# A change to a kernel

A Trainium2 kernel in raw Bass for eight cores. Each change is traced through the code before it is run; then its result is given, and at the end why.

## The inputs

From the reference program:

~~~python
kernel_name = 'mk_seq_preln_d1_jaxref_r8_187753'
_drawn_inputs = setup_inputs
def setup_inputs(seed: int=0):
    np.random.seed(seed)
    _w = jnp.asarray
    def _L0_attn_setup():
        import jax, jax.numpy as jnp
        import numpy as np
        N, L, D_IN, H, HD, D_OUT = (4, 256, 128, 16, 64, 128)
        DIM = H * HD
        key = jax.random.key(seed)
        ks = jax.random.split(key, 5)
        s_in = 1.0 / np.sqrt(D_IN)
        s_d = 1.0 / np.sqrt(DIM)
        return {'data': jax.random.normal(ks[0], (N, L, D_IN), jnp.float32), 'W_qkv': jax.random.uniform(ks[1], (D_IN, 3 * DIM), jnp.float32, -s_in, s_in), 'b_qkv': jax.random.uniform(ks[2], (3 * DIM,), jnp.float32, -s_in, s_in), 'W_out': jax.random.uniform(ks[3], (DIM, D_OUT), jnp.float32, -s_d, s_d), 'b_out': jax.random.uniform(ks[4], (D_OUT,), jnp.float32, -s_d, s_d)}
    _L0_attn_in = _L0_attn_setup()
    def _L0_ffn_setup():
        import jax, jax.numpy as jnp
        import numpy as np
        E = 8
        H = 128
        M = 256
        K = 2
        SE = 1
        BSZ, SEQ = (2, 128)
        W_SCALE = 0.02
        key = jax.random.key(seed)
        ks = jax.random.split(key, 9)
        return {'x': jax.random.normal(ks[0], (BSZ, SEQ, H), jnp.float32), 'gate_w': jax.random.normal(ks[1], (E, H), jnp.float32) * W_SCALE, 'beta': jnp.zeros((E,), jnp.float32), 'gate_proj_w': jax.random.normal(ks[2], (E, H, M), jnp.float32) * W_SCALE, 'up_proj_w': jax.random.normal(ks[3], (E, H, M), jnp.float32) * W_SCALE, 'down_proj_w': jax.random.normal(ks[4], (E, M, H), jnp.float32) * W_SCALE, 'shared_gate_w': jax.random.normal(ks[5], (SE, H, M), jnp.float32) * W_SCALE, 'shared_up_w': jax.random.normal(ks[6], (SE, H, M), jnp.float32) * W_SCALE, 'shared_down_w': jax.random.normal(ks[7], (SE, M, H), jnp.float32) * W_SCALE}
    _L0_ffn_in = _L0_ffn_setup()
    _d = {'L0_attn_data': _L0_attn_in['data'], 'L0_attn_W_qkv': _L0_attn_in['W_qkv'], 'L0_attn_b_qkv': _L0_attn_in['b_qkv'], 'L0_attn_W_out': _L0_attn_in['W_out'], 'L0_attn_b_out': _L0_attn_in['b_out'], 'L0_ffn_gate_w': _L0_ffn_in['gate_w'], 'L0_ffn_beta': _L0_ffn_in['beta'], 'L0_ffn_gate_proj_w': _L0_ffn_in['gate_proj_w'], 'L0_ffn_up_proj_w': _L0_ffn_in['up_proj_w'], 'L0_ffn_down_proj_w': _L0_ffn_in['down_proj_w'], 'L0_ffn_shared_gate_w': _L0_ffn_in['shared_gate_w'], 'L0_ffn_shared_up_w': _L0_ffn_in['shared_up_w'], 'L0_ffn_shared_down_w': _L0_ffn_in['shared_down_w']}
    _x0 = _d['L0_attn_data']
    _d['L0_attn_data'] = jax.random.normal(jax.random.fold_in(jax.random.key(seed), 1), (8, 512, 128), dtype=_x0.dtype)
    del _x0
    return _d
def setup_inputs(seed=0):
    import zlib
    import numpy as np
    out = dict(_drawn_inputs(seed))
    spreads = {'L0_ffn_beta': (0.0, 0.8)}
    factors = {'L0_attn_W_qkv': 3.154,
     'L0_attn_b_out': 3.063,
     'L0_ffn_gate_w': 8.0,
     'L0_ffn_gate_proj_w': 8.0,
     'L0_ffn_up_proj_w': 8.0,
     'L0_ffn_down_proj_w': 8.0,
     'L0_ffn_shared_gate_w': 6.906,
     'L0_ffn_shared_up_w': 6.82,
     'L0_ffn_shared_down_w': 6.831}
    for name, (base, spread) in spreads.items():
        noise = np.random.default_rng([zlib.crc32(name.encode()), seed]).standard_normal(out[name].shape)
        drawn = base * np.exp(spread * noise) if base else spread * noise
        out[name] = jnp.asarray(drawn.astype(out[name].dtype))
    for name, factor in factors.items():
        out[name] = (out[name] * factor).astype(out[name].dtype)
    return out
~~~

## The kernel

This version passes the check below. Parts that the changes do not touch are left out, as marked.

~~~python
from contextlib import ExitStack
import numpy as np
import concourse.bacc as bacc
import concourse.mybir as mybir
from concourse.bass_utils import run_bass_kernel_spmd
F32, F32R, F16, U32 = mybir.dt.float32, mybir.dt.float32r, mybir.dt.float16, mybir.dt.uint32
ALU, ACT, AX = mybir.AluOpType, mybir.ActivationFunctionType, mybir.AxisListType
NCORES = 8
P = 128
L = 512
D = 128
HD = 64
NPAIR = 8
DIM = 2 * HD * NPAIR
KT = L // P
NE, M = 8, 256
MT = M // P
NEXP = NE + 1
WE = 2 * M + MT * D
EPS = 1e-5
SCALE = float(HD) ** -0.5
SHIFT = 32.0
VD = 2 * HD + 1
RAW_SLOTS = 5
def build_program():
# ... lines 26 to 30 left out
    wqk_in = given("wqk", (D, NPAIR, 2, P))
    wv_in = given("wv", (D, DIM))
    wo_in = given("wo", (P, NPAIR, D))
    bias_in = given("bias", (P, 3 * NPAIR + 1))
    gate_in = given("gate", (P, 2 * NE))
# ... lines 36 to 38 left out
    with ctx:
        def sb(name, shape, dt):
            return ctx.enter_context(nc.sbuf_tensor(name, shape, dt))
        def sem(name):
            return ctx.enter_context(nc.semaphore(name))
        def sems(names):
            return [sem(n) for n in names.split()]
# ... lines 46 to 50 left out
        xn = sb("xn", [P, KT, D], F32)
        xT = sb("xT", [P, 2, L], F32R)
        xT_hi, xT_lo = xT[:, 0], xT[:, 1]
        yT = sb("yT", [P, L], F32)
        raw = sb("raw", [P, 2 * DIM + DIM + NPAIR * D], F32)
        raw_qk = raw[:, 0:2 * DIM].rearrange("p (r s d) -> p r s d", r=NPAIR, s=2)
        raw_v = raw[:, 2 * DIM:3 * DIM]
        raw_wo = raw[:, 3 * DIM:].rearrange("p (r d) -> p r d", r=NPAIR)
        raw_exp = [raw[:, i * WE:(i + 1) * WE] for i in range(RAW_SLOTS)]
        wqk = sb("wqk_s", [P, NPAIR, 2, 2, P], F32R)
        wv = sb("wv_s", [P, 2, DIM], F32R)
        wo = sb("wo_s", [P, NPAIR, 2, D], F32R)
        w_exp = sb("w_exp", [P, NEXP, 2, WE], F32R)
        qk = sb("qk", [P, 2, 2, 4, L], F32R)
        q1, q2, k1, k2 = (qk[:, :, :, j] for j in range(4))
        nat = sb("nat", [P, 2, 4, L], F32R)
        oT = sb("oT", [P, 2, L], F32R)
        v_hl = sb("v_hl", [P, KT, 2 * NPAIR, VD], F16)
        prob = sb("prob", [P, 2, 2, KT, L], F16)
        e32 = sb("e32", [P, 2, 2 * L], F32)
        k_first = e32[:, 1, 0:L]
        o_sb = sb("o_sb", [P, KT, P], F32)
        m_row = sb("m_row", [KT, 2, P], F32R)
        mx = sb("mx", [P, 2, KT], F32)
        rec = sb("rec", [P, KT], F32)
        ident = sb("ident", [P, P], F32)
        bias = sb("bias_s", [P, 3 * NPAIR + 1], F32)
        eps = sb("eps", [P, 1], F32)
        stats = sb("stats", [P, KT, 6], F32)
        mv = sb("mv", [P, KT, 2], F32)
        logvar = sb("logvar", [P, KT], F32)
        rstd = sb("rstd", [P, KT], F32)
        gate = sb("gate_s", [P, 2 * NE], F32)
        gsp = sb("gsp", [P, 2, NE], F32R)
        iota8 = sb("iota8", [P, NE], F32)
        route = sb("route", [P, 6, KT, NE], F32)
# ... lines 87 to 95 stand in the diff
        prob32 = prob[:, :, :, :, :].rearrange("p a b c d -> p (a b c d)").bitcast(F32)
# ... lines 97 to 104 stand in the diff
        o_bank, x_bank = bank("o_bank"), bank("x_bank")
        quarter = [b[:, s * L:(s + 1) * L] for b in s_bank for s in range(2)]
        qk_bank = (qv_bank, k_bank)
        H = L // 2
        HALF = [slice(j * H, (j + 1) * H) for j in range(2)]
        HT = KT // 2
# ... lines 111 to 117 stand in the diff
        s_v, s_vh, s_vl, s_ones, s_k2 = sems("v_done v_hi v_lo v_ones k2_ones")
        s_q, s_k, s_kf, s_ot, s_y, s_mt = sems("q_done k_done k_first ot_done y_done mt_done")
        s_mm, s_sm, s_pv, s_exp = sems("max_mm scores_done pv_done exp_done")
        s_qh, s_kh, s_oh, s_mr = sems("q_hi k_hi o_hi mrow")
        s_ql, s_kl, s_ol, s_mx, s_on, s_rec, s_ya, s_pl, s_pd = sems("q_lo k_lo o_lo maxed o_norm o_rec y_acc p_lo p_lo_vector")
        s_put = [sems(f"put_even{h} put_odd{h}") for h in range(2)]
# ... lines 124 to 130 stand in the diff
        m_g, m_u, m_silu, m_sc, m_h, m_hh, m_hl, m_pl, m_dn = sems("g_done u_done silu scaled h_done h_hi h_lo h_lo_pool down_done")
        m_end = sem("last_down_done")
        s_o, s_out = sems("out_done out_put")
        PUT = 3 * 16
        def split3(pe, out_ap, sta_hi, sta_lo, mov_hi, mov_lo, start=True, stop=True):
            pe.matmul(out_ap, sta_hi, mov_hi, start=start, stop=False)
            pe.matmul(out_ap, sta_hi, mov_lo, start=False, stop=False)
            return pe.matmul(out_ap, sta_lo, mov_hi, start=False, stop=stop)
        x2_bank = (qv_bank, x_bank)
        xT_bank = (o_bank, quarter[1], quarter[1], o_bank)
        def ln_tiles(g):
            for i in range(HT):
                t = (g % 2) * HT + i
                yield t, (xn[:, t, :] if g < 2 else x2_bank[g % 2][:, i * D:(i + 1) * D])
        def ln_stats(dve, g):
            for t, src in ln_tiles(g):
                dve.bn_stats(stats[:, t, :], src).then_inc(s_stat, 1)
        def ln_aggr(dve, g):
# ... lines 149 to 151 left out
        def ln_rstd(act, g):
            ts = slice((g % 2) * HT, (g % 2 + 1) * HT)
            act.wait_ge(s_mv, HT * (g + 1))
            act.activation(logvar[:, ts], mv[:, ts, 1], ACT.Ln, bias=eps[:, 0:1]).then_inc(s_lv, 1)
            act.wait_ge(s_lv, g + 1)
            act.activation(rstd[:, ts], logvar[:, ts], ACT.Exp, scale=-0.5).then_inc(s_rstd, 1)
        def ln_norm(dve, g):
            dve.wait_ge(s_rstd, g + 1)
            for t, src in ln_tiles(g):
                dve.tensor_scalar(xn[:, t, :], src, mv[:, t, 0:1], rstd[:, t:t + 1],
                                  ALU.subtract, ALU.mult).then_inc(s_xn, 1)
        def ln_transpose(pe, g):
            for i, (t, _) in enumerate(ln_tiles(g)):
                pe.wait_ge(s_xn, HT * g + i + 1)
                last = pe.transpose(xT_bank[g][:, i * P:(i + 1) * P], xn[:, t, :], ident[:, :])
            last.then_inc(s_tr, 1)
        def xT_high(act, g):
            act.wait_ge(s_tr, g + 1)
            act.activation(xT_hi[:, HALF[g % 2]], xT_bank[g][:, 0:H], ACT.Copy).then_inc(s_xh, 1)
        def xT_low(dve, g):
            dve.wait_ge(s_xh, g + 1)
            dve.tensor_tensor(xT_lo[:, HALF[g % 2]], xT_bank[g][:, 0:H],
                              xT_hi[:, HALF[g % 2]].bitcast(F32), ALU.subtract).then_inc(s_xl, 1)
        FIRST, SECOND = 2, 4
# ... lines 176 to 183 stand in the diff
            act.activation(hi, src, ACT.Copy).then_inc(s_whi, 1)
        def weight_lo(eng, n):
            hi, lo, src = w_parts[n]
            eng.wait_ge(s_whi, n + 1)
            eng.tensor_tensor(lo, src, hi.bitcast(F32), ALU.subtract).then_inc(s_wsp, 1)
        def expert_hi(act, n):
            act.wait_ge(s_er[n % RAW_SLOTS], 16 * (n // RAW_SLOTS + 1))
            act.activation(w_exp[:, n, 0], raw_exp[n % RAW_SLOTS], ACT.Copy).then_inc(s_eh, 1)
        def expert_lo(eng, n, part=slice(0, WE)):
            eng.wait_ge(s_eh, n + 1)
            return eng.tensor_tensor(w_exp[:, n, 1, part], raw_exp[n % RAW_SLOTS][:, part],
# ... lines 195 to 201 stand in the diff
        VCHUNKS, VFIRST, VH, VT = 8, 2, 4, 2
        def v_chunk(i):
            heads, tiles = (i // 2) * VH, (i % 2) * VT
            return slice(heads, heads + VH), slice(tiles, tiles + VT)
        def v_bank(i):
            return o_bank if i == 0 else qv_bank
        def v_bank4(i):
            return v_bank(i)[:, :].rearrange("p (t h d) -> p t h d", t=VT, d=HD)
        def v_at(i, part):
            hs, ts = v_chunk(i)
            return v_hl[:, ts, hs, (slice(0, HD), slice(HD + 1, VD))[part]]
        def max_at(u, h, t):
            if u == 0:
                return (quarter, (o_bank, x_bank, quarter[2], quarter[3]))[h][t]
            if u == 1:
                return ((k_bank, x_bank, o_bank, k_bank), (o_bank, x_bank, qv_bank, x_bank))[h][t]
            if u == 2 and h == 0:
                return (k_bank, x_bank)[t % 2]
            return ((k_bank, qv_bank, x_bank, k_bank), (x_bank, qv_bank, k_bank, k_bank) if u < LAST else (qv_bank, k_bank) * 2)[h][t]
        def mt_at(u, h):
            if u == 0:
                return (quarter[0], x_bank)[h][0:HD + 1, :]
            return (x_bank, x_bank if u == 1 else k_bank)[h][0:KT, 0:P]
        def piece(i):
            return i // 2, i % 2
        LOW_VECTOR = [4 * LAST - 1, 4 * LAST, 4 * LAST + 3]
        def wait_low(eng, n):
            if n in LOW_VECTOR:
                eng.wait_ge(s_pd, LOW_VECTOR.index(n) + 1)
            else:
                eng.wait_ge(s_pl, n + 1 - sum(m < n for m in LOW_VECTOR))
        tail_o_bank = (o_bank, k_bank, o_bank, quarter[2])
        tail_ot_bank = (quarter[0], k_bank)
        def keep_warm(pe, bank, times):
            for _ in range(times):
# ... lines 237 to 243 stand in the diff
            cols = slice(hs.start * HD, hs.stop * HD)
            for j in range(VT):
                t = slice((ts.start + j) * P, (ts.start + j + 1) * P)
                last = split3(pe, v_bank(i)[:, j * VH * HD:(j + 1) * VH * HD], xT_hi[:, t], xT_lo[:, t],
                              wv[:, 0, cols], wv[:, 1, cols])
            last.then_inc(s_v, 1)
        def pe_max(pe, u, h, t):
            ts, hs = slice(t * P, (t + 1) * P), slice(h * HD, (h + 1) * HD)
            pe.wait_ge(s_qh, u + 1)
            pe.wait_ge(s_kh, u + 1)
            pe.matmul(max_at(u, h, t)[:, :], nat[hs, u % 2, 0, ts], nat[hs, u % 2, 2, :],
                      start=True, stop=True).then_inc(s_mm, 1)
        def max_out(u, h, t):
            return mx[:, h, t:t + 1] if u > 0 else o_sb[:, t, HD + h:HD + h + 1]
        def pe_mt(pe, u, h):
            pe.wait_ge(s_mx, 8 * u + 4 * h + 4)
            if u > 0:
                pe.transpose(mt_at(u, h), mx[:, h, :], ident[:, :]).then_inc(s_mt, 1)
                return
            for t in range(KT):
                last = pe.transpose(mt_at(u, h)[:, t * P:(t + 1) * P], o_sb[:, t, h:h + HD + 1], ident[:, :])
            last.then_inc(s_mt, 1)
        def pe_scores(pe, u, i):
# ... lines 267 to 270 left out
            R = HD + 1
            tiles, qs = (range(HT * half, HT * (half + 1)), slice(0, L)) if u < LAST else (range(KT), HALF[half])
            for at, t in enumerate(tiles):
                ts = slice(t * P, (t + 1) * P)
# ... lines 275 to 279 left out
        def pe_pv(pe, u, h, qs, bank=o_bank, first=0):
            for q in qs:
                dst = bank[:, (q - first) * (HD + 1):(q - first + 1) * (HD + 1)]
                for t in range(KT):
                    hi = prob[:, 0, h, t, q * P:(q + 1) * P]
                    lo = prob[:, 1, h, t, q * P:(q + 1) * P]
                    v = v_hl[:, t, 2 * u + h, :]
                    pe.matmul(dst, hi, v[:, 0:HD + 1], start=(t == 0), stop=False)
                    pe.matmul(dst[:, 0:HD], hi, v[:, HD + 1:], start=False, stop=False)
                    last = pe.matmul(dst, lo, v[:, 0:HD + 1], start=False, stop=(t == KT - 1))
            return last
        def pe_pv_first(pe, u, h):
            for i in range(2):
                wait_low(pe, 4 * u + 2 * h + i)
            if (u, h) != (LAST - 1, 1):
                wait(pe, s_on, 2 * u + h)
        def ot_bank(u):
            return x_bank if u < LAST - 1 else qv_bank
        def pe_ot(pe, u):
            pe.wait_ge(s_on, 2 * u + 2)
            for t in range(KT):
                last = pe.transpose(ot_bank(u)[:, t * P:(t + 1) * P], o_sb[:, t, :], ident[:, :])
# ... lines 302 to 308 stand in the diff
            pe.wait_ge(s_kl, 2)
            pe.wait_ge(s_mr, 2)
            pe_max(pe, v, 0, 0)
            pe_max(pe, v, 0, 1)
            pe.wait_ge(s_vl, 1)
            pe_max(pe, v, 0, 2)
            pe_scores(pe, u, 2)
            pe.wait_ge(s_mx, g + 1)
            pe_max(pe, v, 0, 3)
            pe.wait_ge(s_mx, g + 3)
            pe_max(pe, v, 1, 0)
            pe_scores(pe, u, 3)
            pe_mt(pe, v, 0)
            pe_qk(pe, u + 2, 1)
            pe.wait_ge(s_mr, 2 * v + 1)
            pe_max(pe, v, 1, 1)
            pe.wait_ge(s_vl, VFIRST)
# ... lines 326 to 335 left out
            pe.wait_ge(s_kl, v + 2)
# ... lines 337 to 349 left out
        def pe_unit(pe, u):
            v, g = u + 1, 8 * (u + 1)
            if u > 1:
                pe_scores(pe, u, 1)
                pe.wait_ge(s_mr, 2 * v)
                if u <= VCHUNKS - VFIRST:
# ... lines 356 to 383 left out
            pe.wait_ge(s_kl, u + 3)
# ... lines 385 to 389 left out
            if VFIRST + u < VCHUNKS:
# ... lines 391 to 424 left out
        def pe_tail_ot(pe, j):
# ... lines 426 to 428 left out
            for i in range(HT):
                last = pe.transpose(tail_ot_bank[j][:, i * P:(i + 1) * P], o_sb[:, j * HT + i, :], ident[:, :])
            last.then_inc(s_ot, 1)
        def pe_tail_x2(pe, j):
            pe.wait_ge(s_oc, j + 1)
            for i in range(HT):
                ts = slice((j * HT + i) * P, (j * HT + i + 1) * P)
                dst = x2_bank[j][:, i * D:(i + 1) * D]
                last = pe.matmul(dst, o_chan[:, ts], raw_wo[:, LAST], start=False, stop=(i == HT - 1))
            last.then_inc(s_x2, 1)
        def pe_tail(pe):
# ... lines 440 to 456 left out
            for t in range(KT):
                pe.matmul(x2_bank[t // HT][:, (t % HT) * D:(t % HT + 1) * D], yT[:, t * P:(t + 1) * P], ident[:, :],
# ... lines 459 to 468 left out
        def act_hi(act, u, s):
# ... lines 470 to 473 left out
            act.activation(nat[:, u % 2, 2 * s], qk_bank[s][:, :], ACT.Identity,
                           bias=bias[:, s * NPAIR + u:s * NPAIR + u + 1]).then_inc((s_qh, s_kh)[s], 1)
        def act_vh(act, i):
            act.wait_ge(s_v, i + 1)
# ... lines 478 to 494 left out
        def p_low(eng, u, i):
            eng.wait_ge(s_exp, 4 * u + i + 1)
            lows = s_pd if 4 * u + i in LOW_VECTOR else s_pl
            eng.tensor_tensor(prob_at(u, i, 1), by_tile(u, e32[:, i % 2, :]), prob_at(u, i, 0), ALU.subtract).then_inc(lows, 1)
        def act_oh(act, u):
            act.wait_ge(s_ot, u + 1)
            wait(act, s_y, u)
            act.activation(oT[:, 0], ot_bank(u)[:, :], ACT.Identity,
                           bias=bias[:, 2 * NPAIR + u:2 * NPAIR + u + 1]).then_inc(s_oh, 1)
        def act_oc(act, j):
            act.wait_ge(s_ot, LAST + j + 1)
            act.wait_ge(s_el, RAW_SLOTS)
            act.activation(o_chan[:, HALF[j]], tail_ot_bank[j][:, 0:H], ACT.Identity,
                           bias=bias[:, 2 * NPAIR + LAST:2 * NPAIR + LAST + 1]).then_inc(s_oc, 1)
        def dve_ol(dve, u):
            dve.wait_ge(s_oh, u + 1)
            dve.scalar_tensor_tensor(out=oT[:, 1], in0=ot_bank(u)[:, :], scalar=bias[:, 2 * NPAIR + u:2 * NPAIR + u + 1],
                                     in1=oT[:, 0].bitcast(F32), op0=ALU.add, op1=ALU.subtract).then_inc(s_ol, 1)
        def dve_lo(dve, u, s):
            dve.wait_ge((s_qh, s_kh)[s], u + 1)
            dve.scalar_tensor_tensor(out=nat[:, u % 2, 2 * s + 1], in0=qk_bank[s][:, :],
                                     scalar=bias[:, s * NPAIR + u:s * NPAIR + u + 1],
                                     in1=nat[:, u % 2, 2 * s].bitcast(F32), op0=ALU.add,
                                     op1=ALU.subtract).then_inc((s_ql, s_kl)[s], 1)
        def dve_vl(dve, i):
            dve.wait_ge(s_vh, i + 1)
            dve.tensor_tensor(v_at(i, 1), v_bank4(i), v_at(i, 0), ALU.subtract).then_inc(s_vl, 1)
# ... lines 522 to 526 left out
        def dve_mr(dve, u, h):
            dve.wait_ge(s_mt, 2 * u + h + 1)
            wait(dve, s_mp[h], 16 * (u - 1))
            row, src = (m_row[:, h, :], mt_at(u, h)) if u > 0 else (q2[HD:HD + 1, 0, h], mt_at(u, h)[HD:HD + 1, :])
            dve.tensor_scalar(row, src, -1.0, SHIFT, ALU.mult, ALU.add).then_inc(s_mr, 1)
        def dve_norm(dve, u, h, src, ts, n):
            dve.wait_ge(s_pv, n + 1)
            wait(dve, s_on, n)
            o3 = src.rearrange("p (q d) -> p q d", d=HD + 1)
            tiles = ts.stop - ts.start
            dve.reciprocal(rec[:, ts].unsqueeze(2), o3[:, :, HD:HD + 1]).then_inc(s_rec, 1)
            dve.wait_ge(s_rec, n + 1)
            wait(dve, s_ot, u)
            dve.tensor_tensor(o_sb[:, ts, h * HD:(h + 1) * HD], o3[:, :, 0:HD],
                              rec[:, ts].unsqueeze(2).to_broadcast([P, tiles, HD]), ALU.mult).then_inc(s_on, 1)
        def dve_norm_head(dve, u, h, bank=o_bank):
            dve_norm(dve, u, h, bank[:, 0:KT * (HD + 1)], slice(0, KT), 2 * u + h)
        def dve_ya(dve, u):
            dve.wait_ge(s_y, u + 1)
            if u == 0:
                dve.wait_ge(s_xt, 16)
                dve.scalar_tensor_tensor(out=yT[:, :], in0=x_bank[:, :], scalar=bias[:, 3 * NPAIR:], in1=yT[:, :],
                                         op0=ALU.add, op1=ALU.add).then_inc(s_ya, 1)
                return
            dve.wait_ge(s_ya, u)
            dve.tensor_tensor(yT[:, :], x_bank[:, :], yT[:, :], ALU.add).then_inc(s_ya, 1)
        def dve_unit_first(dve):
# ... lines 554 to 561 left out
            dve_lo(dve, u + 2, 1)
            dve_mr(dve, v, 1)
            dve_lo(dve, u + 2, 0)
            dve_norm_head(dve, u, 0)
        def dve_unit(dve, u):
# ... lines 567 to 575 left out
            if nxt2:
                for s in range(2):
                    dve_lo(dve, u + 2, s)
# ... lines 579 to 589 left out
            if VFIRST + u < VCHUNKS:
                dve_vl(dve, VFIRST + u)
        def dve_tail_norm(dve, h, j):
            dve_norm(dve, LAST, h, tail_o_bank[2 * h + j][:, 0:HT * (HD + 1)], slice(j * HT, (j + 1) * HT), 2 * LAST + 2 * h + j)
        def dve_tail(dve):
            p_low(dve, LAST, 0)
            dve_norm_head(dve, LAST - 1, 1, k_bank)
            dve_ya(dve, LAST - 2)
            dve_tail_norm(dve, 0, 0)
            dve_ol(dve, LAST - 1)
            dve_tail_norm(dve, 0, 1)
            p_low(dve, LAST, 3)
            dve_tail_norm(dve, 1, 0)
            dve_ya(dve, LAST - 1)
            dve_tail_norm(dve, 1, 1)
            for j in range(2):
                dve.wait_ge(s_x2, j + 1)
                ln_stats(dve, 2 + j)
                ln_aggr(dve, 2 + j)
            for j in range(2):
# ... lines 610 to 624 stand in the diff
            sp.wait_ge(s_mr, 2 * u + h + 1)
            sp.dma_start(q2[HD:HD + 1, u % 2, h, :].bitcast(F32), m_row[:, h, :].bitcast(F32)).then_inc(s_mp[h], 16)
# ... lines 627 to 633 stand in the diff
                ts = slice(t * P, (t + 1) * P)
                last = split3(pe, k_bank[:, t * NE:(t + 1) * NE], xT_hi[:, ts], xT_lo[:, ts], gsp[:, 0, :], gsp[:, 1, :])
            return last
        def bcast(pe, n):
            pe.wait_ge(s_sel, 2)
            pe.wait_ge(s_cx, 1)
            wait(pe, m_cr, n - 1)
            pe.matmul(c_bank[:, :], sel[:, n - 1], cT, start=True, stop=True).then_inc(m_cb, 1)
        def wait_split(pe, n):
            if n in LATE:
                pe.wait_ge(s_ev, 2 * (LATE.index(n) + 1))
            else:
                pe.wait_ge(s_el, n + 1)
        def up_gate(pe, n, k, cols=slice(0, L)):
            g = slice(k * P, (k + 1) * P)
            wait(pe, m_silu, MT * (n - 1) + k + 1)
            return split3(pe, g_bank[k][:, cols], w_exp[:, n, 0, g], w_exp[:, n, 1, g], xT_hi[:, cols], xT_lo[:, cols])
        def up_value(pe, n, k, cols=slice(0, L)):
            u = slice(M + k * P, M + (k + 1) * P)
            wait(pe, m_h, MT * (n - 1) + k + 1)
            return split3(pe, u_bank[k][:, cols], w_exp[:, n, 0, u], w_exp[:, n, 1, u], xT_hi[:, cols], xT_lo[:, cols])
        def up(pe, n):
            wait_split(pe, n)
            if n == NEXP - 1:
                for k in range(MT):
                    up_gate(pe, n, k).then_inc(m_g, 1)
                for k in range(MT):
                    up_value(pe, n, k).then_inc(m_u, 1)
                return
            for k in range(MT):
# ... lines 664 to 673 stand in the diff
                up_value(pe, n, k).then_inc(m_u, 1)
        def down_half(pe, n, k, bank, cols, start, stop):
            hs, d = h_sp[:, n % 2], slice(2 * M + k * D, 2 * M + (k + 1) * D)
            wait_h_low(pe, n, k)
            pe.matmul(bank[:, cols], w_exp[:, n, 0, d], hs[:, 0, k, cols], start=start, stop=False)
            pe.matmul(bank[:, cols], w_exp[:, n, 0, d], hs[:, 1, k, cols], start=False, stop=False)
            return pe.matmul(bank[:, cols], w_exp[:, n, 1, d], hs[:, 0, k, cols], start=False, stop=stop)
        def down(pe, n):
            if n < NEXP - 1:
                for k in range(MT):
                    last = down_half(pe, n, k, y_bank, slice(0, L), False, n == NEXP - 2 and k == MT - 1)
                last.then_inc(m_dn, 1)
            else:
                pe.wait_ge(m_cr, NEXP - 1)
                for k in range(MT - 1):
                    for j in range(2):
                        down_half(pe, n, k, end_bank[j], HALF[j], k == 0, False)
                for j in range(2):
# ... lines 692 to 695 left out
            act.activation(h_sp[:, n % 2, 0, k], hf[:, n % 2, k], ACT.Copy).then_inc(m_hh, 1)
        LOW_POOL = (NEXP - 2, MT - 1)
        def h_low(eng, n, k):
            eng.wait_ge(m_hh, MT * n + k + 1)
            hs = h_sp[:, n % 2]
            lows = m_pl if (n, k) == LOW_POOL else m_hl
            eng.tensor_tensor(hs[:, 1, k], hf[:, n % 2, k], hs[:, 0, k].bitcast(F32), ALU.subtract).then_inc(lows, 1)
        def wait_h_low(eng, n, k):
            if (n, k) == LOW_POOL:
                eng.wait_ge(m_pl, 1)
            else:
                wait(eng, m_hl, MT * n + k + 1 - ((n, k) > LOW_POOL))
        EARLY = LAST - 1
        LATE = range(EARLY, NEXP)
        with nc.Block() as block:
            @block.sync
            def _(sp):
                for j in range(2):
# ... lines 714 to 729 stand in the diff
                        put_m(sp, u + 1, 1)
                    if u + 2 < NPAIR:
                        put(sp, u + 2, 0)
                        put(sp, u + 2, 1)
                    if u > 0:
                        put_m(sp, u + 1, 1)
                    if u < 2:
                        for n in ((0,), range(1, RAW_SLOTS))[u]:
                            load_expert(sp, n)
                    elif u - 2 + RAW_SLOTS < NEXP:
                        load_expert(sp, u - 2 + RAW_SLOTS)
                for j in range(2):
                    sp.wait_ge(s_o, j + 1)
                    sp.dma_start(out_t[:, HALF[j]], o_out[:, HALF[j]]).then_inc(s_out, 16)
                sp.wait_ge(s_out, 32)
            @block.gpsimd
            def _(pool):
                pool.memset(ident[:, :], 0.0).then_inc(s_cst, 1)
                pool.wait_ge(s_cst, 1)
                pool.affine_select(out=ident[:, :], in_=ident[:, :], compare_op=ALU.not_equal, fill=1.0,
                                   base=0, pattern=[[-1, P]], channel_multiplier=1).then_inc(s_cst, 1)
                pool.memset(o_sb[:, :, 0:HD + 2], 0.0).then_inc(s_oz, 1)
                pool.memset(v_hl[:, :, :, HD:HD + 1], 1.0).then_inc(s_ones, 1)
# ... lines 753 to 786 stand in the diff
                pool.wait_ge(s_osp, 1)
                pool.tensor_tensor(oT[:, 1], o_chan, oT[:, 0].bitcast(F32), ALU.subtract).then_inc(s_osp, 1)
                for n in range(1, NEXP - 1):
                    pool.wait_ge(m_cr, n)
                    for k in range(MT):
                        pool.wait_ge(m_silu, MT * n + k + 1)
                        wait(pool, m_h, MT * (n - 1) + k + 1)
                        pool.tensor_tensor(sc[:, k], sl[:, k], cb[:, n % 2], ALU.mult).then_inc(m_sc, 1)
                h_low(pool, *LOW_POOL)
            @block.vector
            def _(dve):
                dve.memset(eps[:, :], EPS).then_inc(s_eps, 1)
                dve.memset(k2[HD:HD + 1].bitcast(F32), 1.0).then_inc(s_k2, 1)
                dve.wait_ge(s_x[0], 16)
                ln_stats(dve, 0)
                ln_aggr(dve, 0)
                dve.wait_ge(s_x[1], 16)
                ln_stats(dve, 1)
                ln_aggr(dve, 1)
                ln_norm(dve, 0)
                ln_norm(dve, 1)
                xT_low(dve, 0)
                xT_low(dve, 1)
                dve.wait_ge(s_bias, 16)
                dve_lo(dve, 0, 0)
                dve.wait_ge(s_oz, 1)
                for t in range(KT):
                    dve_max(dve, 0, 0, t)
                dve_max(dve, 0, 1, 0)
                dve_mr(dve, 0, 0)
# ... lines 817 to 824 stand in the diff
                    dve_unit(dve, u)
                dve_tail(dve)
                steps = [0]
                def step(ins):
                    ins.then_inc(s_rt, 1)
                    steps[0] += 1
                    return steps[0]
                def by_expert(t):
                    return t.unsqueeze(1).to_broadcast([P, KT, NE])
                dve.wait_ge(s_gs, 3)
                dve.wait_ge(s_sg, 1)
                n = step(dve.tensor_tensor(zb, lg_bank, by_expert(gate[:, NE:]), ALU.add))
                dve.wait_ge(s_rt, n)
                for t in range(KT):
                    n = step(dve.max(top[:, t, :], zb[:, t, :]))
                dve.wait_ge(s_rt, n)
                for t in range(KT):
                    n = step(dve.max_index(idx[:, t, :], top[:, t, :], zb[:, t, :]))
                plus = step(dve.tensor_scalar(sig, sig, 1.0, None, ALU.add))
                dve.wait_ge(s_rt, n)
                n = step(dve.tensor_copy(tmp, idx[:, :, :]))
                dve.wait_ge(s_rt, plus)
                inverse = step(dve.reciprocal(cw, sig))
                dve.wait_ge(s_rt, n)
                n = step(dve.tensor_tensor(both[:, :, :, :], iota8[:, :].unsqueeze(1).unsqueeze(1).to_broadcast([P, KT, 2, NE]),
                                           tmp[:, :, 0:2].unsqueeze(3).to_broadcast([P, KT, 2, NE]), ALU.is_equal))
                dve.wait_ge(s_rt, n)
                n = step(dve.tensor_tensor(mask, both[:, :, 0, :], both[:, :, 1, :], ALU.add))
# ... lines 853 to 859 stand in the diff
                router_steps.append(n)
                for n in range(NEXP):
                    for k in range(MT):
                        dve.wait_ge(m_u, MT * n + k + 1)
                        weighted = 0 < n < NEXP - 1
                        dve.wait_ge(m_sc, MT * (n - 1) + k + 1) if weighted else dve.wait_ge(m_silu, MT * n + k + 1)
                        wait_h_low(dve, n - 2, k)
                        dve.tensor_tensor(hf[:, n % 2, k], u_bank[k], (sc if weighted else sl)[:, k], ALU.mult).then_inc(m_h, 1)
                    if n == 0:
                        dve.wait_ge(s_ct, 1)
                        dve.tensor_copy(cT, ct_bank).then_inc(s_cx, 1)
                    h_low(dve, n, 0)
                    if 1 <= n <= 2 * len(LATE):
                        part = slice((n - 1) % 2 * (WE // 2), ((n - 1) % 2 + 1) * (WE // 2))
                        expert_lo(dve, LATE[(n - 1) // 2], part).then_inc(s_ev, 1)
                    if (n, 1) != LOW_POOL:
                        h_low(dve, n, 1)
                dve.wait_ge(m_dn, NEXP - 1)
                dve.tensor_tensor(yT[:, :], y_bank[:, :], yT[:, :], ALU.add).then_inc(s_ya, 1)
# ... lines 879 to 881 left out
                    dve.wait_ge(m_end, j + 1)
                    dve.tensor_tensor(o_out[:, HALF[j]], end_bank[j][:, HALF[j]], cb[:, (NEXP - 1) % 2, HALF[j]], ALU.mult).then_inc(s_wt, 1)
                for j in range(2):
                    dve.wait_ge(s_wt, j + 1)
                    dve.tensor_tensor(o_out[:, HALF[j]], o_out[:, HALF[j]], yT[:, HALF[j]], ALU.add).then_inc(s_o, 1)
            @block.scalar
            def _(act):
                act.preload_act_table_set("natural_log_exp_and_others")
                act.wait_ge(s_eps, 1)
                for g in range(2):
                    ln_rstd(act, g)
                weight_hi(act, 0)
                for g in range(2):
                    xT_high(act, g)
                weight_hi(act, 1)
                act.wait_ge(s_bias, 16)
                for s in range(2):
# ... lines 899 to 915 stand in the diff
                    if u > 1:
                        act_exp(act, u, 0)
                    act_exp(act, u, 1)
                    if u + 2 < NPAIR:
                        for s in range(2):
                            act_hi(act, u + 2, s)
                    if u + 1 == LAST:
                        expert_hi(act, u - 1)
                    act_exp(act, u, 2)
                    if u < LAST - 1:
                        act_oh(act, u - 1)
                    act_exp(act, u, 3)
                    if u == LAST - 1:
                        act_oh(act, u - 1)
                    if u < VCHUNKS - VFIRST:
                        act_vh(act, VFIRST + u)
                    if u + 1 < LAST:
# ... lines 933 to 944 left out
                act.wait_ge(s_lg, 1)
                act.activation(sig, lg_bank, ACT.Exp, scale=-1.0).then_inc(s_sg, 1)
# ... lines 947 to 974 left out
            def _(pe):
# ... lines 976 to 998 left out
                pe.wait_ge(s_wsp, 2)
# ... lines 1000 to 1010 left out
                pe.wait_ge(s_gs, 3)
                for j in range(2):
                    pe.wait_ge(s_xl, 3 + j)
                    last = logits(pe, j)
                last.then_inc(s_lg, 1)
                up(pe, 0)
                pe.wait_ge(s_osp, 2)
                split3(pe, y_bank[:, :], wo[:, LAST, 0], wo[:, LAST, 1], oT[:, 0], oT[:, 1], stop=False)
# ... lines 1019 to 1027 left out
def kernel(L0_attn_data, L0_attn_W_qkv, L0_attn_b_qkv, L0_attn_W_out, L0_attn_b_out, L0_ffn_gate_w,
# ... lines 1029 to 1034 left out
    wqk = w_qkv[:, :2 * DIM].reshape(D, 2, NPAIR, P).transpose(0, 2, 1, 3)
    bias = np.concatenate([b_qkv.reshape(3 * NPAIR, P).T, np.asarray(L0_attn_b_out).reshape(D, 1)], axis=1)
    gate = np.concatenate([np.asarray(L0_ffn_gate_w).T, np.broadcast_to(np.asarray(L0_ffn_beta), (P, NE))], axis=1)
# ... lines 1038 to 1041 left out
    shared = {
        "wqk": np.ascontiguousarray(wqk),
        "wv": np.ascontiguousarray(w_qkv[:, 2 * DIM:]),
        "wo": np.ascontiguousarray(partition_first(np.asarray(L0_attn_W_out))),
        "bias": np.ascontiguousarray(bias),
        "gate": np.ascontiguousarray(gate),
# ... lines 1048 to 1055 left out
~~~

## The check

Each version is built for the chip and then run in the instruction-level simulator with its race detector on. The run must end, and the outputs must be finite and agree with the reference within bounds. A version can fail by a data race, a semaphore race, a deadlock, NaN or inf, wrong values, a read of memory that it has not written, or a refusal by the build. The simulator fills memory that was never written with NaN and refuses most reads of bytes that still belong to an earlier tile. The race detector takes semaphore waits and drains, with what follows from them, as order. Queue order serves between TensorE's matmuls and transposes, except in the row-tile case below; on another engine it does not order a compute instruction's write after an earlier compute instruction's read, whatever the distance. It also counts as data races, when nothing orders them, two engines on one PSUM bank and 32-partition quadrant, reads included; two matmuls from different row tiles of one tiling mode into one bank and quadrant; and two Pool instructions in which different Q7 cores both read or both write the same 16 partitions, the cores being counted from each operand's start partition. A wait on an engine's compute instruction covers its earlier compute instructions. Most reads of SBUF or PSUM bytes last written under another tensor's name are refused, padding included.

## Change 1, to the kernel above

~~~diff
--- before.py
+++ after.py
@@ -87,9 +87,8 @@
         zb, top, mask, tmp, sig, cw = (route[:, j] for j in range(6))
         idx = sb("idx", [P, KT, NE], U32)
         both = sb("both", [P, KT, 2, NE], F32)
-        c_pad = wv[:, 0, 0:KT * P].rearrange("p (t r) -> p t r", t=KT)
-        c_hl = c_pad[:, :, 0:2 * NE].rearrange("p t (s e) -> p t s e", s=2)
-        sel16 = sb("sel16", [P, NE], F32)
+        c_hl = sb("c_hl", [P, KT, 2, NE], F32R)
+        sel16 = sb("sel16", [2 * NE, NE], F32)
         h_sp = qk[:, 0].rearrange("p h s q -> p (h s q)").rearrange("p (b s m q) -> p b s m q", b=2, s=2, m=MT)
         sl = e32[:, 0].rearrange("p (m q) -> p m q", m=MT)
         sc = e32[:, 1].rearrange("p (m q) -> p m q", m=MT)
@@ -97,8 +96,8 @@
         hf = prob32[:, 0:4 * L].rearrange("p (b m q) -> p b m q", b=2, m=MT)
         cb = prob32[:, 4 * L:6 * L].rearrange("p (b q) -> p b q", b=2)
         o_out = prob32[:, 6 * L:7 * L]
-        cT = nat[:, 0, 0]
-        sel = nat[:, 0, 1:3].rearrange("r j (e m) -> r (j e) m", m=P)
+        cT = nat[0:2 * NE, 0, 0]
+        sel = nat[0:2 * NE, 0, 1:3].rearrange("r j (e m) -> r (j e) m", m=P)
         o_chan = raw[:, (RAW_SLOTS - 1) * WE:(RAW_SLOTS - 1) * WE + L]
         qv_bank, k_bank = bank("q_bank"), bank("k_bank")
         s_bank = [bank(f"scores{i}", 2 * L) for i in range(2)]
@@ -111,7 +110,7 @@
         LAST = NPAIR - 1
         s_x = sems("x_in0 x_in1")
         s_xt, s_bias, s_gate = sems("xt_in bias_in gate_in")
-        s_wr = sems("raw_qk_first_in raw_v_in raw_qk_second_in raw_qk_rest_in raw_wo_in")
+        s_wr = sems("raw_qk_first_in raw_v_in raw_qk_second_in raw_wo_in raw_qk_rest_in")
         s_cst, s_oz, s_sel, s_eps, s_stat, s_mv, s_lv, s_rstd, s_xn = sems("identity o_zeros selectors eps stats mean_var log_var rstd normalised")
         s_tr, s_xh, s_xl, s_x2 = sems("x_transposed x_hi x_lo residual_by_tokens")
         s_whi, s_wsp = sems("w_hi w_split")
@@ -124,7 +123,7 @@
         s_mp = sems("m_put0 m_put1")
         s_er = sems(" ".join(f"raw_expert{i}" for i in range(RAW_SLOTS)))
         s_eh, s_el, s_ev = sems("expert_hi expert_lo expert_lo_vector")
-        s_gs, s_lg, s_rt, s_sg, s_cz = sems("gate_split logits route_step route_exp c_zeros")
+        s_gs, s_lg, s_rt, s_sg = sems("gate_split logits route_step route_exp")
         s_ct, s_cx = sems("c_transposed c_by_expert")
         s_oc, s_osp, s_wt = sems("o_by_channels o_split last_weighted")
         m_cb, m_cr = sems("c_bcast c_read")
@@ -176,8 +175,9 @@
         w_parts = [(wqk[:, 0:FIRST, :, 0, :], wqk[:, 0:FIRST, :, 1, :], raw_qk[:, 0:FIRST]),
                    (wv[:, 0, :], wv[:, 1, :], raw_v),
                    (wqk[:, FIRST:SECOND, :, 0, :], wqk[:, FIRST:SECOND, :, 1, :], raw_qk[:, FIRST:SECOND]),
-                   (wqk[:, SECOND:, :, 0, :], wqk[:, SECOND:, :, 1, :], raw_qk[:, SECOND:]),
-                   (wo[:, :, 0, :], wo[:, :, 1, :], raw_wo)]
+                   (wo[:, :, 0, :], wo[:, :, 1, :], raw_wo),
+                   (wqk[:, SECOND:, :, 0, :], wqk[:, SECOND:, :, 1, :], raw_qk[:, SECOND:])]
+        SPLIT_WO, SPLIT_REST = 4, 5
         def weight_hi(act, n):
             hi, _, src = w_parts[n]
             act.wait_ge(s_wr[n], 16)
@@ -195,7 +195,7 @@
                                      w_exp[:, n, 0, part].bitcast(F32), ALU.subtract)
         def load_expert(sp, n):
             if n < RAW_SLOTS:
-                sp.wait_ge(s_wsp, len(w_parts))
+                sp.wait_ge(s_wsp, SPLIT_REST)
             else:
                 sp.wait_ge(s_el, n - RAW_SLOTS + 1)
             sp.dma_start(raw_exp[n % RAW_SLOTS], exp_in[n]).then_inc(s_er[n % RAW_SLOTS], 16)
@@ -237,7 +237,7 @@
                 pe.transpose(bank[:, 0:P], ident[:, :], ident[:, :])
         def pe_qk(pe, u, s):
             w = wqk[:, u, s]
-            pe.wait_ge(s_wsp, 1 if u < FIRST else 3 if u < SECOND else 4)
+            pe.wait_ge(s_wsp, 1 if u < FIRST else 3 if u < SECOND else SPLIT_REST)
             split3(pe, qk_bank[s][:, :], w[:, 0], w[:, 1], xT_hi, xT_lo).then_inc((s_q, s_k)[s], 1)
         def pe_v(pe, i):
             hs, ts = v_chunk(i)
@@ -302,7 +302,7 @@
             last.then_inc(s_ot, 1)
         def pe_y(pe, u):
             pe.wait_ge(s_ol, u + 1)
-            pe.wait_ge(s_wsp, len(w_parts))
+            pe.wait_ge(s_wsp, SPLIT_WO)
             split3(pe, x_bank[:, :], wo[:, u, 0], wo[:, u, 1], oT[:, 0], oT[:, 1]).then_inc(s_y, 1)
         def pe_unit_first(pe):
             u, v, g = 0, 1, 8
@@ -610,15 +610,22 @@
                 ln_norm(dve, 2 + j)
             for j in range(2):
                 xT_low(dve, 2 + j)
+        HEAD_ROWS = (slice(0, HD), slice(HD, P))
         def put(sp, u, h):
+            put_first(sp, u, h)
+            put_last(sp, u, h)
+        def put_first(sp, u, h):
             sp.wait_ge(s_ql, u + 1)
             sp.wait_ge(s_kh, u + 1)
             if u >= 2:
                 sp.wait_ge(s_sm, 4 * (u - 2) + 2 * h + 2)
-            A, B = slice(0, HD), slice(HD, P)
-            src, par = (A, B)[h], u % 2
+            A = slice(0, HD)
+            src, par = HEAD_ROWS[h], u % 2
             sp.dma_start(qk[A, par, h, 0:3].bitcast(F32), nat[src, par, 0:3].bitcast(F32)).then_inc(s_put[h][par], 16)
             sp.dma_start(k2[A, par, h].bitcast(F32), nat[src, par, 2].bitcast(F32)).then_inc(s_put[h][par], 16)
+        def put_last(sp, u, h):
+            B = slice(HD, P)
+            src, par = HEAD_ROWS[h], u % 2
             sp.wait_ge(s_kl, u + 1)
             sp.dma_start(qk[B, par, h, 0:4:2].bitcast(F32), nat[src, par, 0:4:3].bitcast(F32)).then_inc(s_put[h][par], 16)
         def put_m(sp, u, h):
@@ -627,7 +634,7 @@
         g_bank, u_bank = quarter[0:2], quarter[2:4]
         c_bank, y_bank = qv_bank, x_bank
         lg_bank = k_bank[:, 0:KT * NE].rearrange("p (t e) -> p t e", e=NE)
-        ct_bank = o_bank[:, :]
+        ct_bank = o_bank[0:2 * NE, :]
         end_bank = (o_bank, c_bank)
         def logits(pe, j):
             for t in range(j * HT, (j + 1) * HT):
@@ -664,10 +671,9 @@
                 up_gate(pe, n, k).then_inc(m_g, 1)
                 if k == 0 and n == 1:
                     pe.wait_ge(s_rt, router_steps[0])
-                    pe.wait_ge(s_cz, 1)
                     for t in range(KT):
                         last = pe.transpose(ct_bank[:, t * P:(t + 1) * P],
-                                            c_pad[:, t].bitcast(F32), ident[:, :])
+                                            c_hl[:, t].rearrange("p s e -> p (s e)").bitcast(F32), ident[:, :])
                     last.then_inc(s_ct, 1)
                 if k == 1 and n == 1:
                     bcast(pe, 1)
@@ -714,16 +720,19 @@
                     ts = slice(j * HT, (j + 1) * HT)
                     sp.dma_start(xn[:, ts, :], x_in[:, ts, :]).then_inc(s_x[j], 16)
                 sp.dma_start(raw_qk[:, 0:FIRST], wqk_in[:, 0:FIRST]).then_inc(s_wr[0], 16)
+                sp.dma_start(bias[:, :], bias_in).then_inc(s_bias, 16)
                 sp.dma_start(raw_v, wv_in).then_inc(s_wr[1], 16)
-                sp.dma_start(bias[:, :], bias_in).then_inc(s_bias, 16)
                 sp.dma_start(raw_qk[:, FIRST:SECOND], wqk_in[:, FIRST:SECOND]).then_inc(s_wr[2], 16)
-                sp.dma_start(raw_qk[:, SECOND:], wqk_in[:, SECOND:]).then_inc(s_wr[3], 16)
+                for h in range(2):
+                    put_first(sp, 0, h)
+                for h in range(2):
+                    put_last(sp, 0, h)
+                sp.dma_start(raw_wo, wo_in).then_inc(s_wr[3], 16)
+                put(sp, 1, 0)
+                put(sp, 1, 1)
+                sp.dma_start(raw_qk[:, SECOND:], wqk_in[:, SECOND:]).then_inc(s_wr[4], 16)
                 sp.dma_start(yT[:, :], xt_in).then_inc(s_xt, 16)
-                sp.dma_start(raw_wo, wo_in).then_inc(s_wr[4], 16)
                 sp.dma_start(gate[:, :], gate_in).then_inc(s_gate, 16)
-                for u in range(2):
-                    put(sp, u, 0)
-                    put(sp, u, 1)
                 for u in range(NPAIR - 1):
                     put_m(sp, u + 1, 0)
                     if u == 0:
@@ -753,34 +762,36 @@
                 pool.iota(iota8[:, :], pattern=[[1, NE]], base=0, channel_multiplier=0,
                           allow_small_or_imprecise_dtypes=True).then_inc(s_gs, 1)
                 pool.wait_ge(s_cst, 2)
-                pool.tensor_tensor(sel16[:, :], ident[:, 0:NE], ident[:, NE:2 * NE], ALU.add).then_inc(s_sel, 1)
-                for n in range(2):
-                    weight_lo(pool, n)
+                pool.tensor_tensor(sel16[:, :], ident[0:2 * NE, 0:NE], ident[0:2 * NE, NE:2 * NE], ALU.add).then_inc(s_sel, 1)
+                weight_lo(pool, 0)
                 pool.wait_ge(s_kf, 1)
                 pool.tensor_tensor(nat[:, 0, 3], k_first, nat[:, 0, 2].bitcast(F32), ALU.subtract).then_inc(s_kl, 1)
-                for n in range(2, len(w_parts)):
-                    weight_lo(pool, n)
-                pool.wait_ge(s_gate, 16)
-                pool.tensor_copy(gsp[:, 0, :], gate[:, 0:NE]).then_inc(s_gs, 1)
-                pool.wait_ge(s_gs, 2)
-                pool.tensor_tensor(gsp[:, 1, :], gate[:, 0:NE], gsp[:, 0, :].bitcast(F32), ALU.subtract).then_inc(s_gs, 1)
+                weight_lo(pool, 1)
+                weight_lo(pool, 2)
                 for u in range(LAST):
                     for i in range(4):
                         if 4 * u + i not in LOW_VECTOR:
                             p_low(pool, u, i)
+                        if (u, i) == (0, 1):
+                            weight_lo(pool, 3)
+                    if u == 0:
+                        weight_lo(pool, 4)
+                    if u == 1:
+                        pool.wait_ge(s_gate, 16)
+                        pool.tensor_copy(gsp[:, 0, :], gate[:, 0:NE]).then_inc(s_gs, 1)
+                        pool.wait_ge(s_gs, 2)
+                        pool.tensor_tensor(gsp[:, 1, :], gate[:, 0:NE], gsp[:, 0, :].bitcast(F32), ALU.subtract).then_inc(s_gs, 1)
                     if u == LAST - 1:
                         expert_lo(pool, u - 2).then_inc(s_el, 1)
                     if u not in (0, LAST - 2):
                         expert_lo(pool, u - 1).then_inc(s_el, 1)
                 for i in (1, 2):
                     p_low(pool, LAST, i)
-                pool.wait_ge(s_v, VCHUNKS)
-                pool.memset(c_pad.bitcast(F32), 0.0).then_inc(s_cz, 1)
                 pool.wait_ge(s_mm, 8 * LAST)
                 for h in range(2):
                     pool.wait_ge(s_put[h][0], PUT * (NPAIR // 2))
                 pool.wait_ge(s_sel, 1)
-                pool.tensor_copy(sel, sel16[:, :].unsqueeze(2).to_broadcast([P, NE, P])).then_inc(s_sel, 1)
+                pool.tensor_copy(sel, sel16[:, :].unsqueeze(2).to_broadcast([2 * NE, NE, P])).then_inc(s_sel, 1)
                 pool.wait_ge(s_oc, 2)
                 pool.wait_ge(s_y, LAST)
                 pool.tensor_copy(oT[:, 0], o_chan).then_inc(s_osp, 1)
@@ -817,8 +828,9 @@
                 for t in range(1, KT):
                     dve_max(dve, 0, 1, t)
                 dve_lo(dve, 1, 0)
+                dve.wait_ge(s_kl, 1)
+                dve_lo(dve, 1, 1)
                 dve_mr(dve, 0, 1)
-                dve_lo(dve, 1, 1)
                 dve_vl(dve, 0)
                 dve_unit_first(dve)
                 for u in range(1, LAST):
@@ -853,7 +865,6 @@
                 dve.wait_ge(s_rt, n)
                 n = step(dve.tensor_tensor(cw, cw, mask, ALU.mult))
                 dve.wait_ge(s_rt, n)
-                dve.wait_ge(s_cz, 1)
                 n = step(dve.tensor_copy(c_hl[:, :, 0, :], cw))
                 dve.wait_ge(s_rt, n)
                 n = step(dve.tensor_tensor(c_hl[:, :, 1, :], cw, c_hl[:, :, 0, :].bitcast(F32), ALU.subtract))
@@ -899,17 +910,17 @@
                     act_hi(act, 0, s)
                 act.activation(k_first, k_bank[:, :], ACT.Identity, bias=bias[:, NPAIR:NPAIR + 1]).then_inc(s_kf, 1)
                 weight_hi(act, 2)
-                weight_hi(act, 3)
                 for s in range(2):
                     act_hi(act, 1, s)
-                weight_hi(act, 4)
                 act_exp(act, 0, 0)
                 for i in range(VFIRST):
                     act_vh(act, i)
+                weight_hi(act, 3)
                 for i in range(1, 4):
                     act_exp(act, 0, i)
                 for s in (1, 0):
                     act_hi(act, 2, s)
+                weight_hi(act, 4)
                 act_exp(act, 1, 0)
                 act_vh(act, VFIRST)
                 for u in range(1, LAST):
~~~

### Trace

1. Hunks in order.
 - `c_hl` becomes its own tensor [128,4,2,8] F32R; `c_pad`, a view of `wv`, goes; `sel16` shrinks to 16 partitions.
 - `cT` and `sel` become 16-partition views of `nat`.
 - `s_wr` names are swapped (index 3 is wo, 4 is the qk rest). `s_cz` is dropped.
 - `w_parts` is reordered, with `SPLIT_WO, SPLIT_REST = 4, 5`, used in `load_expert`, `pe_qk` and `pe_y`.
 - `put` is split into `put_first` and `put_last`.
 - `ct_bank` is `o_bank[0:16]`; the transposes read [128,16] and drop the `s_cz` wait.
 - SP reorders its loads among the puts of units 0 and 1.
 - Pool moves `weight_lo` 1, 3, 4 and the gate split, and loses the memset with its `s_v` wait.
 - DVE waits `s_kl` 1, swaps `dve_lo(1,1)` ahead of `dve_mr(0,1)`, and drops `s_cz`.
 - Act moves `weight_hi(3)` and `(4)` later.

2. Space. The visible tensors are summed in bytes per partition.
 - xn 2048, xT 4096, yT 2048, raw 16384, wqk 16384, wv 8192, wo 8192, w_exp 55296: 112640.
 - qk 32768, nat 16384, oT 4096, v_hl 16512, prob 16384, e32 8192: running 206976.
 - o_sb 2048, m_row 1024, mx 32, rec 16, ident 512, bias 100, eps 4, stats 96, mv 32, logvar and rstd 32: running 210872.
 - gate 64, gsp 64, iota8 32, route 768, idx 128, both 256, sel16 32, new c_hl 256: 212472.
 - The Trainium skill's SBUF page gives 224 KiB less 16 KiB of scratch, about 208 KiB (about 212,800). Rounding each small tensor up to 32 bytes adds 104, giving 212576, so about 250 bytes remain. Lines 46 to 50 are left out and could allocate more, so this closes only on the visible sum.

3. Weight indices. `w_parts[3]` is wo and `s_wr[3]` belongs to `sp.dma_start(raw_wo, wo_in)`; index 4 matches `raw_qk[:, SECOND:]`. Act runs `weight_hi` 0,1,2,3,4 and Pool `weight_lo` 0,1,2,3,4, so `s_wsp` has one incrementing engine. The value 4 means wo is split, as `pe_y` needs; 5 means the rest, as `pe_qk` for u≥4 needs. Units 2 and 3 wait for 3, which is `w_parts[2]`. The values agree.

4. Does `load_expert` overwrite raw data still being read? Slots 0 to 4 cover raw columns 0 to 3839, touching qk, v and wo. `sp.wait_ge(s_wsp, SPLIT_REST)` covers all five Pool reads, and each Pool read waited for the matching Act read through `s_whi`. Ordered.

5. SP start. `put_first(0,h)` waits `s_ql` 1 and `s_kh` 1. `put_last(0,h)` waits `s_kl` 1, from Pool after `weight_lo(0)` and `s_kf`. Act gives `k_first` before `weight_hi(2)`, and needs only loads 0, 1 and bias, all issued earlier. Then wo loads. `put(1,h)` needs `s_ql` 2, `s_kh` 2 and `s_kl` 2, from `dve_lo(1,0)`, `act_hi(1,1)` and `dve_lo(1,1)`; none of them waits for wo or the rest. Then load 4 issues.

6. Can Act hang at `weight_hi(3)`? It follows `act_exp(0,0)` and both `act_vh`; these need `s_wsp` 2 and put 0, and wo is queued right after `put_last(0,1)`. `weight_hi(4)` follows `act_hi(2,·)`; its load follows `put(1,1)`. Pool reaches `weight_lo(4)` after `p_low(0,3)`, whose exponential precedes `weight_hi(4)` on Act. No cycle in printed lines.

7. SP in the loop, u=0: `put_m(1,·)`, `put(2,·)`, then `load_expert(0)` waiting for 5. `put(2,1)` needs `s_sm` 4, scores of unit 0, and `dve_lo(2,·)`. Act's `act_hi(2,·)` comes before `weight_hi(4)`, and the latter's data was requested long before. Unit 1's scores need `put_m(1,·)`, which is ahead of the load. Unit 2 needs later puts, while the Pool split completes in unit 0. It proceeds.

8. `s_kl` has two producers at its start: Pool gives 1, DVE gives 2. Could DVE's increment satisfy `put_last(0)` before Pool's lands? The added `dve.wait_ge(s_kl, 1)` before `dve_lo(1, 1)` fixes the order. The swap against `dve_mr(0,1)` would hang only if `pe_qk(1,1)` sat behind a wait for `s_mr` 2; PE lines 976 to 998 and 1000 to 1010 are left out. Printed `pe_unit_first` first waits `s_mr` 2 beside `s_kl` 2, both after unit 1's projections.

9. `k_first` shares `e32[:, 1]` with `act_exp(0,1)`. Pool's read gives `s_kl` 1, which `put_last(0)` awaits; `s_put` still receives three 16s per head. The score wait is in lines 267 to 270, left out, but the count of PUT = 48 is unchanged.

10. Put split bytes. For unit 0, head 1's first part now precedes head 0's last. The targets are different h indices, and `put_last` writes j = 0 and 2 on the upper half, so the ones row of k2 (j = 3) stays. Units from 2 on call both parts in the old order with the same `s_sm` wait.

11. Bias, xt and gate. Bias loads earlier. `yT` is first used under `s_xt` 16 in `dve_ya`. Pool waits `s_gate` 16 in u=1 before the gsp split; `s_gs` reaches 3 there and DVE and PE wait for 3. The copy-then-subtract pair has `s_gs` 2 between, which covers the Q7 cores.

12. Removed waits. `s_cz` guarded zeros in `wv`; `s_v` guarded PE reads of `wv`. `c_hl` no longer lies in `wv`, so both lose their object. c_hl has one writer, DVE, in two halves of all 128 partitions; PE waits `router_steps[0]`, the last step. No byte is unwritten.

13. Transpose shape. Input [128,16], identity [128,128], output `ct_bank[:, t*128:...]` with 16 partitions: four fill 512 columns. `pe_mt` has the same form with [128,4]. `tensor_copy(cT, ct_bank)` is [16,512] on both sides and reads only written rows.

14. Broadcast. `sel` is [16,8,128], written by Pool from `sel16` [16,8]; `ident[0:16, 0:8] + ident[0:16, 8:16]` gives rows e and e+8 a one in column e, so hi and lo parts are summed. The matmul has K=16, M=128, N=512 and fits one bank. Dropped rows were zeros, so values match.

15. Does the K=16 tile race in `c_bank`? Earlier full-array writes there were read by DVE before `s_cx`, which `bcast` awaits; the final `end_bank[1]` matmuls follow `m_cr` 8. Successive bcasts share one row tile. Closed.

16. Is `cT` written over `nat` still being read by a put or by the max matmuls? `dve.wait_ge(s_ct, 1)` comes from PE after its unit 6 scores, which consumed the puts. `sel` keeps `s_mm` and `s_put` waits, and bcast waits `s_sel` 2.

17. Weighing: no fault follows from the printed lines. The tightest points are about 250 spare bytes and the `dve_lo(1,1)` move against hidden PE order. The riskiest new access is the second `s_kl` increment, closed by `dve.wait_ge(s_kl, 1)`. The forecast is a pass.

Verdict before the run: it passes the check (chance of passing: 84 in 100).

### Result

The version passed the check. It also gave the right result on a Trainium2 chip.

## Why change 1 passed

A near version failed with a semaphore race:

~~~text
SemaphoreRace: DVE (I-431) increments semaphore 145:k_lo from 1 to 2 and is not ordered after SP (I-67)'s wait for it >= 1, which can be met by Pool (I-236) (incremented it to 1) and also by this update: on hardware the wait may pass after either.
~~~

From that version to this one:

~~~diff
--- before.py
+++ after.py
@@ -829,4 +829,5 @@
                     dve_max(dve, 0, 1, t)
                 dve_lo(dve, 1, 0)
+                dve.wait_ge(s_kl, 1)
                 dve_lo(dve, 1, 1)
                 dve_mr(dve, 0, 1)
~~~

The easiest place to break was `s_kl`, whose first increment is Pool's and whose second is DVE's. Pool subtracts from `k_first` after `pool.wait_ge(s_kf, 1)`. `dve_lo(dve, 1, 1)` waits only for `s_kh` 2, and Act supplies that in program order after `k_first` without waiting for Pool's subtract. `put_last(sp, 0, h)` waits for `s_kl` 1 and then copies `nat` part 3, which Pool writes. The added `dve.wait_ge(s_kl, 1)` puts Pool's increment before DVE's, so only Pool can meet that wait.

The near version differs by this line alone. Its message names DVE taking `k_lo` from 1 to 2, unordered after SP's wait for 1, which Pool met. On hardware DVE's increment could come first and release SP before Pool's low half is written. The rule, that a wait must not be open to different unordered increments, comes from the message. In the kernel before the change, `dve_mr(dve, 0, 1)` and its wait for `s_mt` 2 stood ahead of `dve_lo(dve, 1, 1)`. Its link to Pool's increment likely ran through PE lines that are left out.

The new wait cannot hang: Pool needs only `weight_lo(pool, 0)` and `s_kf` 1, neither behind this DVE instruction.

The trace in hindsight. Step 8 decided it: it asked whether DVE's increment could stand in for Pool's and closed it with the added wait. Step 17 names the same access.

Step 5 is false in "needs only loads 0, 1 and bias": `k_first` comes from a projection of xT, so both `x_in` loads (`s_x[0]`, `s_x[1]`) are needed too. They are issued first, so its conclusion stands. The space sum recounts to 212472, then 212576 rounded, with about 250 left.

Steps 2, 6, 8, 9 and 16 lean on left-out lines: hidden allocations, PE's score and put waits, and in step 8 "both after unit 1's projections". The pass settles that the build finds space and that moving `dve_lo(dve, 1, 1)` causes no hang.

To carry over. When an instruction that increments a shared semaphore is moved ahead of another wait, check that the engine owing the earlier count is still ordered before it, or that a wait for that count stands in front of the moved instruction.
